# A change to a kernel

A Trainium2 kernel in raw Bass. Each change is traced through the code before it is run; then its result is given, and at the end why.

## The inputs

From the reference program:

~~~python
kernel_name = 'mk_macaron_d1_jaxref_r8_f735e7'
_drawn_inputs = setup_inputs
def setup_inputs(seed: int=0):
    np.random.seed(seed)
    _w = jnp.asarray
    def _L0_attn_setup():
        import jax, jax.numpy as jnp
        import numpy as np
        D_MODEL = 128
        N_HEADS = 16
        D_HEAD = D_MODEL // N_HEADS
        EPS = 1e-06
        B, N = (1, 256)
        def _phi(x):
            return jax.nn.elu(x) + 1.0
        def _split_heads(y, b, n):
            return y.reshape(b, n, N_HEADS, D_HEAD).transpose(0, 2, 1, 3)
        key = jax.random.key(seed)
        ks = jax.random.split(key, 10)
        s = 1.0 / np.sqrt(D_MODEL)
        return {'x': jax.random.normal(ks[0], (B, N, D_MODEL), dtype=jnp.float32), 'mask': jnp.tril(jnp.ones((N, N), dtype=bool)), 'Wq': jax.random.normal(ks[1], (D_MODEL, D_MODEL), dtype=jnp.float32) * s, 'bq': jax.random.normal(ks[2], (D_MODEL,), dtype=jnp.float32) * s, 'Wk': jax.random.normal(ks[3], (D_MODEL, D_MODEL), dtype=jnp.float32) * s, 'bk': jax.random.normal(ks[4], (D_MODEL,), dtype=jnp.float32) * s, 'Wv': jax.random.normal(ks[5], (D_MODEL, D_MODEL), dtype=jnp.float32) * s, 'bv': jax.random.normal(ks[6], (D_MODEL,), dtype=jnp.float32) * s, 'Wo': jax.random.normal(ks[7], (D_MODEL, D_MODEL), dtype=jnp.float32) * s, 'bo': jax.random.normal(ks[8], (D_MODEL,), dtype=jnp.float32) * s}
    _L0_attn_in = _L0_attn_setup()
    def _L0_ffn_setup():
        import jax, jax.numpy as jnp
        import numpy as np
        NUM_EXPERTS = 8
        TOP_K = 2
        B, S, D, DF = (4, 256, 128, 512)
        key = jax.random.key(seed)
        ks = jax.random.split(key, 5)
        scale_in = 1.0 / np.sqrt(D)
        scale_ff = 1.0 / np.sqrt(DF)
        return {'x': jax.random.normal(ks[0], (B, S, D), dtype=jnp.float32), 'Wg': jax.random.normal(ks[1], (D, NUM_EXPERTS), dtype=jnp.float32) * scale_in, 'W1': jax.random.normal(ks[2], (NUM_EXPERTS, D, DF), dtype=jnp.float32) * scale_in, 'b1': jnp.zeros((NUM_EXPERTS, DF), dtype=jnp.float32), 'W2': jax.random.normal(ks[3], (NUM_EXPERTS, DF, D), dtype=jnp.float32) * scale_ff, 'b2': jnp.zeros((NUM_EXPERTS, D), dtype=jnp.float32)}
    _L0_ffn_in = _L0_ffn_setup()
    _d = {'L0_attn_x': _L0_attn_in['x'], 'L0_attn_mask': _L0_attn_in['mask'], 'L0_attn_Wq': _L0_attn_in['Wq'], 'L0_attn_bq': _L0_attn_in['bq'], 'L0_attn_Wk': _L0_attn_in['Wk'], 'L0_attn_bk': _L0_attn_in['bk'], 'L0_attn_Wv': _L0_attn_in['Wv'], 'L0_attn_bv': _L0_attn_in['bv'], 'L0_attn_Wo': _L0_attn_in['Wo'], 'L0_attn_bo': _L0_attn_in['bo'], 'L0_ffn_Wg': _L0_ffn_in['Wg'], 'L0_ffn_W1': _L0_ffn_in['W1'], 'L0_ffn_b1': _L0_ffn_in['b1'], 'L0_ffn_W2': _L0_ffn_in['W2'], 'L0_ffn_b2': _L0_ffn_in['b2']}
    _x0 = _d['L0_attn_x']
    _d['L0_attn_x'] = jax.random.normal(jax.random.fold_in(jax.random.key(seed), 1), (1, 2048, 128), dtype=_x0.dtype)
    del _x0
    return _d
def setup_inputs(seed=0):
    import zlib
    import numpy as np
    out = dict(_drawn_inputs(seed))
    spreads = {'L0_ffn_b1': (0.0, 0.1), 'L0_ffn_b2': (0.0, 0.1)}
    factors = {'L0_attn_bq': 22.089, 'L0_attn_bk': 26.072, 'L0_attn_Wq': 3.116}
    for name, (base, spread) in spreads.items():
        noise = np.random.default_rng([zlib.crc32(name.encode()), seed]).standard_normal(out[name].shape)
        drawn = base * np.exp(spread * noise) if base else spread * noise
        out[name] = jnp.asarray(drawn.astype(out[name].dtype))
    for name, factor in factors.items():
        out[name] = (out[name] * factor).astype(out[name].dtype)
    return out
~~~

## The kernel

This version passes the check below. Parts that the changes do not touch are left out, as marked.

~~~python
from contextlib import ExitStack
import concourse.bass as bass
from concourse import mybir
F32 = mybir.dt.float32
F32R = mybir.dt.float32r
BF16 = mybir.dt.bfloat16
I32 = mybir.dt.int32
U32 = mybir.dt.uint32
ALU = mybir.AluOpType
ACT = mybir.ActivationFunctionType
AX = mybir.AxisListType
P = 128
RING = 3
def at_least(eng, sem, value):
    if isinstance(value, int) and value <= 0:
        return
    eng.wait_ge(sem, value)
def macaron_kernel(nc, x_d, xT_d, Wa, ba, Wo, Wg, W1b, W2, b2, out_d):
    D, T = xT_d.shape
    E, DF = W2.shape[0], W2.shape[1]
    H, DH = 16, D // 16
    NT = T // P
    FC = DF // P
    TOPK = 2
    NL = TOPK * T // P
    NS = NL + E - 1
    QD = 3 * D
    VE = DH + 1
    LN_EPS, ATT_EPS = 1e-5, 1e-6
    CH = 4
    WARM_GATE = (4, 5)
    ACT_NORMS = 10
    WARM_COUNTS, WARM_HOTS, WARM_INVERSE, WARM_EXPERTS, WARM_PREFIX = 8, 4, 4, 8, 8
    NC = NT // CH
    KT = TOPK * NT
    HOTS = ((0, 8), (8, 15), (15, 22))
    ACT_HOTS = ((22, 27), (27, 32))
    GATHERS = 6
    WEIGHTS = 6
    PLACES = 2
    ITEM_STEPS = 21
    assert D == P and NS % RING == 0 and GATHERS % RING == 0 and WEIGHTS % RING == 0 and T & (T - 1) == 0
    with ExitStack() as ctx:
        def sb(name, shape, dt=F32):
            return ctx.enter_context(nc.sbuf_tensor(name, shape, dt))
        def sem(name):
            return ctx.enter_context(nc.semaphore(name))
        banks = ctx.enter_context(nc.psum_tensor("banks", [P, 8, 512], F32))
        ident = sb("ident", [P, P])
        blank = sb("blank", [P, 4 * P], BF16)
        tri = sb("tri", [P, P])
# ... lines 52 to 55 left out
        before = sb("before", [P, E, E])
# ... lines 57 to 100 left out
        gate_x = sb("gate_x", [P, NT, E])
# ... lines 102 to 104 left out
        std_mid = sb("std_mid", [P, NT])
# ... lines 106 to 156 left out
        h_act = sb("h_act", [P, RING, DF])
        y_back = sb("y_back", [P, TOPK, NT, P])
        xg = y_back[:, :, :, :].rearrange("p k t d -> p (k t) d")
        y_sum = y_back[:, :, :, :].rearrange("p k t d -> p (k t d)")
        diag = sb("diag", [P, NT, P])
        xa = sb("xa", [P, 2, P])
        xaT = sb("xaT", [P, 2, P])
        neg = sb("neg", [P, 2, 2 * P])
        expo = sb("expo", [P, 2, 2 * P])
        qk = sb("qk", [P, 2, 2 * P])
        vx = sb("vx", [P, 2, VE, H])
        qT = sb("qT", [P, 2, P])
        kv = sb("kv", [P, 2, DH, P])
        state = sb("state", [P, H * VE])
        state_raw = sb("state_raw", [P, H * VE])
        prod = sb("prod", [P, VE * P])
        local = sb("local", [P, VE, H])
        nd = sb("nd", [P, VE, H])
        den = sb("den", [P, H])
        rden = sb("rden", [P, H])
        merged = sb("merged", [P, 2, P])
        mT = sb("mT", [P, 2, P])
        xn_rows = [nc.dram_tensor(f"xn_rows{f}", [T, D], F32).ap() for f in range(2)]
        y_rows = [nc.dram_tensor(f"y_rows{f}", [TOPK * T, D], F32).ap() for f in range(2)]
        x_in = [sem(f"x_in{c}") for c in range(NC)]
        wg_in, w2_in, b2_in, attn_in = map(sem, ("wg_in", "w2_in", "b2_in", "attn_in"))
        w1b_in = [sem(f"w1b_in{r}") for r in range(WEIGHTS)]
        experts_ready, expert_w_ready = sem("experts_ready"), sem("expert_w_ready")
        w_all_ready, w_allT_ps, w_allT_sb = map(
            sem, ("w_all_ready", "w_allT_ps", "w_allT_sb"))
        half_ready, diag_ready, mix_ps, x_mid = map(sem, ("half_ready", "diag_ready", "mix_ps", "x_mid"))
        const_step, consts, blank_ready = sem("const_step"), sem("consts"), sem("blank_ready")
        center_ready, fold_ps, fold_sb, bo_added = map(sem, ("center_ready", "fold_ps", "fold_sb", "bo_added"))
        shift_step = sem("shift_step")
        out_in, gate_ps, gate_sb, gate_x_sb, gate_m_sb = map(
            sem, ("out_in", "gate_ps", "gate_sb", "gate_x_sb", "gate_m_sb"))
        dve_step = sem("dve_step")
        spread_ready, std_ready, shift_ready = sem("spread_ready"), sem("std_ready"), sem("shift_ready")
# ... lines 195 to 199 left out
        chosen_ready, counts_ps, before_ps = sem("chosen_ready"), sem("counts_ps"), sem("before_ps")
        stats_ready = sem("stats_ready")
        att_var, att_rstd, ln3_root, ln3_step, ln3_ready = map(
            sem, ("att_var", "att_rstd", "ln3_root", "ln3_step", "ln3_ready"))
        hi_ready = sem("hi_ready")
        inter_ps = sem("inter_ps")
        hot_ready, back_ps, table_ready = sem("hot_ready"), sem("back_ps"), sem("table_ready")
        lo_ready, off_ready, act_hot_ready = sem("lo_ready"), sem("off_ready"), sem("act_hot_ready")
        gap_ready, gap_exp_ready = sem("gap_ready"), sem("gap_exp_ready")
        gathered = [sem(f"gathered{r}") for r in range(GATHERS)]
        scattered = sem("scattered")
        xg_ps, xg_sb, h_ps, h_biased, h_gelu = map(sem, ("xg_ps", "xg_sb", "h_ps", "h_biased", "h_gelu"))
        y_ps, y_sb = map(sem, ("y_ps", "y_sb"))
        y_loaded = [[sem(f"y_loaded{k}_{c}") for c in range(NC)] for k in range(TOPK)]
        xa_sb, xa_ps, xaT_sb, qkv_ps = map(sem, ("xa_sb", "xa_ps", "xaT_sb", "qkv_ps"))
        neg_sb, exp_sb, v_sb, phi_sb = map(sem, ("neg_sb", "exp_sb", "v_sb", "phi_sb"))
        qT_ps, qT_sb, kv_sb, prefix_ps = map(sem, ("qT_ps", "qT_sb", "kv_sb", "prefix_ps"))
        state_ps, state_sb, raw_sb = map(sem, ("state_ps", "state_sb", "raw_sb"))
        prod_sb, local_sb, nd_sb, den_sb, rden_sb = map(sem, ("prod_sb", "local_sb", "nd_sb", "den_sb", "rden_sb"))
        merged_sb, m_ps, mT_sb, proj_ps, x_attn = map(sem, ("merged_sb", "m_ps", "mT_sb", "proj_ps", "x_attn"))
        x_final, out_stored = sem("x_final"), sem("out_stored")
        item_step, tiles_ready, zeroed = sem("item_step"), sem("tiles_ready"), sem("zeroed")
        xg_bank = banks[:, 0, 0:P]
        def y_bank(r): return banks[:, 5 + r, 0:P]
        def h_bank(r): return banks[:, 2 + r, :]
        w_allT_bank = banks[:, 1, 0:P]
        def mix_bank(c): return banks[:, (1, 2, 0, 3)[c], :]
        PARTS = (((0, NT // 2), (NT // 2, NT)), ((0, NT - 1), (NT - 1, NT)))
        def logit_bank(k): return banks[:, (6, 0)[k], 0:NT * (E + 1)]
        def parts_done(f, k):
            return len(PARTS[0]) * f + k + 1
        before_bank = banks[:, 7, 0:NT * E]
        count_bank = banks[:, 1, 0:E]
        back_bank = banks[:, 0, 0:2 * NL]
        prefix_bank = banks[:, 0:3, 0:VE // 3 * P]
        qkv_bank = banks[:, 4, 0:QD + E]
        xa_bank, qT_bank = banks[:, 5, 0:P], banks[:, 5, P:2 * P]
        gate_bank = banks[:, 5, 0:2 * E]
        inter_bank = banks[:, 3, 0:H * VE]
        proj_bank, m_bank = banks[:, 6, 0:P + E], banks[:, 6, 2 * P:3 * P]
        state_bank = banks[:, 7, 0:H * VE]
        def uses(r, ring, n):
            return (n - 1 - r) // ring + 1
        block = ctx.enter_context(nc.Block())
        @block.sync
        def _(sp):
# ... lines 246 to 248 left out
            for c in range(NC):
                sp.dma_start(x[:, c * CH:(c + 1) * CH, :], x_d[:, c * CH:(c + 1) * CH, :]).then_inc(x_in[c], 16)
            sp.dma_start(w_attn[:, 0:QD + P], Wa).then_inc(attn_in, 16)
            sp.dma_start(bias[:, :], ba).then_inc(attn_in, 16)
            sp.dma_start(w_out[:, :], Wo).then_inc(out_in, 16)
# ... lines 254 to 268 left out
                def stage(i, r):
                    e = sp.value_load(expert_i[P - 1:P, bass.ds(i, 1)], min_val=0, max_val=E - 1)
                    at_least(sp, h_ps, base + i - WEIGHTS + 1)
                    at_least(sp, h_biased, base + i - WEIGHTS + 1)
                    sp.dma_start(w1b[:, r, :], W1b[bass.ds(e, 1), :, :].rearrange("a p n -> (a p) n")).then_inc(w1b_in[r], 16)
# ... lines 274 to 292 left out
        def _(pool):
            g = nc.gpsimd
            g.memset(center[:, :], -1.0 / D).then_inc(const_step, 1)
            g.memset(wg_mid[:, E:E + 1], 1.0 / D).then_inc(mid_sb, 1)
            g.memset(eps[:, :], LN_EPS).then_inc(const_step, 1)
            pool.wait_ge(const_step, 2)
            g.affine_select(out=center[:, :], in_=center[:, :], compare_op=ALU.not_equal, fill=1.0 - 1.0 / D, base=0,
                            pattern=[[-1, P]], channel_multiplier=1).then_inc(center_ready, 1)
            g.memset(ident[:, :], 0.0).then_inc(const_step, 1)
            g.memset(tri[:, :], 1.0).then_inc(const_step, 1)
            g.memset(strict_bf[:, :], 1.0).then_inc(const_step, 1)
            g.memset(before[:, :, :], 1.0).then_inc(const_step, 1)
            g.memset(upto[:, :, :], 1.0).then_inc(const_step, 1)
            g.memset(head_mask[:, :, :], 1.0).then_inc(const_step, 1)
            pool.wait_ge(const_step, 8)
            g.memset(ones_bf[:, :], 1.0).then_inc(consts, 1)
            g.affine_select(out=strict_bf[:, :], in_=strict_bf[:, :], compare_op=ALU.is_ge, fill=0.0, base=-1,
                            pattern=[[1, P]], channel_multiplier=-1).then_inc(consts, 1)
            g.affine_select(out=before[:, :, :], in_=before[:, :, :], compare_op=ALU.is_ge, fill=0.0, base=-1,
                            pattern=[[1, E], [-1, E]], channel_multiplier=0).then_inc(consts, 1)
            g.affine_select(out=upto[:, :, :], in_=upto[:, :, :], compare_op=ALU.is_ge, fill=0.0, base=0,
                            pattern=[[1, E], [-1, E]], channel_multiplier=0).then_inc(consts, 1)
            flt = dict(allow_small_or_imprecise_dtypes=True)
            g.iota(slot_no[:, :], pattern=[[1, NS]], base=0, channel_multiplier=0, **flt).then_inc(consts, 1)
            g.iota(lane_no[:, :], pattern=[[1, P]], base=0, channel_multiplier=0, **flt).then_inc(consts, 1)
            g.iota(tile_no[:, :, :], pattern=[[1, NT], [0, NL]], base=0, channel_multiplier=0, **flt).then_inc(consts, 1)
            g.iota(own_lane[:, :], pattern=[[P, TOPK]], base=0, channel_multiplier=1, **flt).then_inc(consts, 1)
            g.affine_select(out=tri[:, :], in_=tri[:, :], compare_op=ALU.is_ge, fill=0.0, base=0,
                            pattern=[[1, P]], channel_multiplier=-1).then_inc(consts, 1)
            g.affine_select(out=ident[:, :], in_=ident[:, :], compare_op=ALU.not_equal, fill=1.0, base=0,
                            pattern=[[-1, P]], channel_multiplier=1).then_inc(consts, 1)
            g.memset(per_feature[:, :], 1.0 / D).then_inc(consts, 1)
            g.affine_select(out=head_mask[:, :, :], in_=head_mask[:, :, :], compare_op=ALU.is_ge, fill=0.0, base=0,
                            pattern=[[0, VE], [-DH, H]], channel_multiplier=1).then_inc(const_step, 1)
            pool.wait_ge(const_step, 9)
            g.affine_select(out=head_mask[:, :, :], in_=head_mask[:, :, :], compare_op=ALU.is_ge, fill=0.0,
                            base=DH - 1, pattern=[[0, VE], [DH, H]], channel_multiplier=-1).then_inc(consts, 1)
            g.memset(minus_half[:, :], -0.5).then_inc(const_step, 1)
            g.memset(halves_scale[:, :, 0], -0.5).then_inc(const_step, 1)
            g.memset(halves_scale[:, :, 1], 1.0 / D).then_inc(const_step, 1)
            g.memset(quarter[:, :], 0.25).then_inc(const_step, 1)
            pool.wait_ge(const_step, 13)
            g.memset(vx[:, :, :, :], 1.0).then_inc(consts, 1)
            g.memset(state[:, :], 0.0).then_inc(consts, 1)
            pool.wait_ge(rstd_ready, 1)
            for t in range(ACT_NORMS, NT):
                pool.wait_ge(x_in[t // CH], 16)
                g.tensor_scalar(xn[:, t, :], x[:, t, :], neg_mean[:, t:t + 1], rstd[:, t:t + 1],
                                ALU.add, ALU.mult).then_inc(xn_pool, 1)
            def ffn_moves(f):
                pool.wait_ge(xn_stored, 16 * NC * (f + 1))
                pool.wait_ge(table_ready, f + 1)
                lag = 18
                for n in range(NL + lag):
                    if n < NL:
                        at_least(pool, xg_ps, NL * f + n - GATHERS + 1)
                        g.indirect_dma_start(
                            out=xg[:, n, :], out_offset=None, in_=xn_rows[f][:, :],
                            in_offset=bass.IndirectOffsetOnAxis(ap=src_row[:, n:n + 1], axis=0),
                        ).then_inc(gathered[n % GATHERS], 16)
                    i = n - lag
                    if i >= 0:
                        pool.wait_ge(y_sb, NS * f + i + E)
                        g.indirect_dma_start(
                            out=y_rows[f][:, :],
                            out_offset=bass.IndirectOffsetOnAxis(ap=pair_row[:, i:i + 1], axis=0),
                            in_=xg[:, i, :], in_offset=None,
                        ).then_inc(scattered, 16)
            def reciprocal_root(k):
                a, b = k * CH, (k + 1) * CH
                pool.wait_ge(att_var, min(k, 1) + 1)
                g.tensor_tensor(rstd[:, a:b], var[:, a:b], minus_half[:, a:b], ALU.pow).then_inc(att_rstd, 1)
            ffn_moves(0)
            reciprocal_root(0)
            def outer(i):
                r = i % 2
                pool.wait_ge(phi_sb, i + 1)
                pool.wait_ge(v_sb, i + 1)
                at_least(pool, prefix_ps, i - 1)
                k4 = qk[:, r, P:2 * P].rearrange("p (h d) -> p h d", h=H).unsqueeze(1).to_broadcast([P, DH, H, DH])
                v4 = vx[:, r, 0:DH, :].unsqueeze(3).to_broadcast([P, DH, H, DH])
                o4 = kv[:, r, :, :].rearrange("p e (h d) -> p e h d", h=H)
                g.tensor_tensor(o4, k4, v4, ALU.mult).then_inc(kv_sb, 1)
            def ln3_moments(b):
                t = b * CH
                pool.wait_ge(stats_ready, NT + t + CH)
                at_least(pool, ln3_ready, b)
                st = stats[:, t:t + CH, :]
                g.tensor_tensor(halves_3[:, :, :], st[:, :, 1:3], st[:, :, 4:6], ALU.add).then_inc(ln3_step, 1)
                g.tensor_tensor(apart_3[:, :], st[:, :, 1], st[:, :, 4], ALU.subtract).then_inc(ln3_step, 1)
                pool.wait_ge(ln3_step, b * 7 + 2)
                g.tensor_tensor(halves_3[:, :, :], halves_3[:, :, :], halves_scale[:, :, :], ALU.mult).then_inc(ln3_step, 1)
                g.tensor_tensor(apart_quarter_3[:, :], apart_3[:, :], quarter[:, :], ALU.mult).then_inc(ln3_step, 1)
                pool.wait_ge(ln3_step, b * 7 + 4)
                g.tensor_tensor(apart_3[:, :], apart_3[:, :], apart_quarter_3[:, :], ALU.mult).then_inc(ln3_step, 1)
                g.tensor_tensor(var_3[:, :], halves_3[:, :, 1], eps[:, :], ALU.add).then_inc(ln3_step, 1)
                pool.wait_ge(ln3_step, b * 7 + 6)
                g.tensor_tensor(var_3[:, :], var_3[:, :], apart_3[:, :], ALU.add).then_inc(ln3_step, 1)
            def ln3_roots(b):
                t = b * CH
                pool.wait_ge(ln3_step, b * 7 + 7)
                g.tensor_tensor(rstd_3[:, t:t + CH], var_3[:, :], minus_half[:, 0:CH], ALU.pow).then_inc(ln3_root, 1)
                pool.wait_ge(ln3_root, b + 1)
                g.tensor_tensor(shift_3[:, t:t + CH], halves_3[:, :, 0], rstd_3[:, t:t + CH], ALU.mult).then_inc(ln3_ready, 1)
            def add_bo(j):
                pool.wait_ge(xa_sb, 2 * j + 2)
                x2 = x[:, 2 * j:2 * j + 2, :]
                g.tensor_tensor(x2, x2, w_fold[:, QD + E:].unsqueeze(1).to_broadcast([P, 2, P]), ALU.add).then_inc(bo_added, 1)
            def own_heads(i):
                pool.wait_ge(raw_sb, i + 1)
                pool.wait_ge(inter_ps, i + 1)
                g.tensor_tensor(state[:, :], state_raw[:, :], head_mask[:, :, :].rearrange("p e h -> p (e h)"),
                                ALU.mult).then_inc(state_sb, 1)
            for i in range(NT):
# ... lines 407 to 409 left out
                if i == 0:
                    pool.wait_ge(fold_sb, 1)
                if i % 2 == 0:
                    add_bo(i // 2)
# ... lines 414 to 424 left out
        def _(act):
            s = nc.scalar
            def ffn(f):
                if f == 0:
# ... lines 429 to 439 left out
                    act.wait_ge(spread_ready, NT)
                    s.activation(std[:, :], spread[:, :], ACT.Sqrt, scale=1.0 / D, bias=eps[:, 0:1]).then_inc(std_ready, 1)
                    act.wait_ge(rstd_ready, 1)
                    for t in range(ACT_NORMS):
                        s.activation(xn[:, t, :], x[:, t, :], ACT.Identity, bias=shift[:, t:t + 1],
                                     scale=rstd[:, t:t + 1]).then_inc(xn_ready, 1)
                act.wait_ge(lo_ready, f + 1)
                first = ACT_HOTS[0][0]
                for k, (a, b) in enumerate(ACT_HOTS):
# ... lines 449 to 452 left out
                    s.activation(lo_hot[:, a:b, :], off[:, a - first:b - first, :], ACT.Relu, scale=-1.0,
                                 bias=tri[:, P - 1:P]).then_inc(act_hot_ready, 1)
                if f == 0:
                    act.wait_ge(fold_ps, 2)
                    s.copy(w_fold[:, 0:QD], banks[:, 4, 0:QD])
                    s.copy(w_fold[:, QD + E:], banks[:, 4, QD:]).then_inc(fold_sb, 1)
                    act.wait_ge(gate_ps, 1)
                    s.copy(w_fold[:, QD:QD + E], wg_mid[:, 0:E]).then_inc(gate_sb, 1)
                    s.copy(w_attn[:, QD + P:], gate_bank[:, 0:E]).then_inc(gate_sb, 1)
                    s.copy(gate_const[:, :], gate_bank[:, E:]).then_inc(gate_sb, 1)
                s.activation(warm[:, f, 0:1], tri[:, 0:1], ACT.Exp)
# ... lines 464 to 467 left out
                def rows(n):
                    act.wait_ge(xg_ps, NL * f + n + 1)
                    s.copy(xgT[:, n * P:(n + 1) * P], xg_bank).then_inc(xg_sb, 1)
                    s.activation(y_sum[:, n * P:(n + 1) * P], ident[:, :], ACT.Copy, scale=0.0).then_inc(zeroed, 1)
                def step(i, r, lead=True):
                    if lead:
                        rows(i + 2)
                    act.wait_ge(h_biased, base + i + 1)
                    at_least(act, y_ps, base + i - RING + 1)
                    s.activation(h_act[:, r, :], h_pre[:, r, :], ACT.Gelu_apprx_tanh).then_inc(h_gelu, 1)
                def weights(t):
                    s.activation(diag[:, t, :], ident[:, :], ACT.Copy, scale=half_w[:, 0, t:t + 1]).then_inc(diag_ready, 1)
                rows(0)
                rows(1)
# ... lines 482 to 492 left out
                if f == 0:
                    s.activation(warm[:, f, 2:3], tri[:, 0:1], ACT.Exp)
            ffn(0)
            def norm_3(t):
                act.wait_ge(ln3_ready, t // CH + 1)
                s.activation(xn[:, t, :], x[:, t, :], ACT.Identity,
                             bias=shift_3[:, t:t + 1], scale=rstd_3[:, t:t + 1]).then_inc(xn_ready, 1)
            def gate_out(i):
                act.wait_ge(proj_ps, i + 1)
                if i + 1 < NT:
                    act.wait_ge(x_attn, i + 1)
                s.activation(gate_m[:, i, :], proj_bank[:, P:], ACT.Copy).then_inc(gate_m_sb, 1)
            def norm(i):
                if i % CH == 0:
                    act.wait_ge(shift_ready, i // CH + 1)
                at_least(act, xa_ps, i - 1)
                s.activation(xa[:, i % 2, :], x[:, i, :], ACT.Identity,
                             bias=shift[:, i:i + 1], scale=rstd[:, i:i + 1]).then_inc(xa_sb, 1)
            def pre(i):
                r = i % 2
                act.wait_ge(xa_ps, i + 1)
                at_least(act, qkv_ps, i - 1)
                s.copy(xaT[:, r, :], xa_bank).then_inc(xaT_sb, 1)
                act.wait_ge(qkv_ps, i + 1)
                at_least(act, exp_sb, i - 1)
                s.activation(neg[:, r, :], qkv_bank[:, 0:2 * P], ACT.Relu, scale=-1.0).then_inc(neg_sb, 1)
                at_least(act, kv_sb, i - 1)
                at_least(act, state_ps, i - 1)
                s.copy(vx[:, r, 0:DH, :], qkv_bank[:, 2 * P:QD].rearrange("p (h d) -> p d h", h=H)).then_inc(v_sb, 1)
                s.activation(gate_x[:, i, :], qkv_bank[:, QD:], ACT.Copy, scale=std_mid[:, i:i + 1]).then_inc(gate_x_sb, 1)
                act.wait_ge(neg_sb, i + 1)
                at_least(act, phi_sb, i - 1)
                s.activation(expo[:, r, :], neg[:, r, :], ACT.Exp, scale=-1.0).then_inc(exp_sb, 1)
            def post(i):
                act.wait_ge(m_ps, i + 1)
                at_least(act, proj_ps, i - 1)
                s.copy(mT[:, i % 2, :], m_bank).then_inc(mT_sb, 1)
            act.wait_ge(consts, 14)
            norm(0)
            norm(1)
            pre(0)
            pre(1)
            norm(2)
            NORM_LAG = 2 * CH + 3
            for i in range(NT):
                act.wait_ge(qT_ps, i + 1)
                at_least(act, inter_ps, i - 1)
                s.copy(qT[:, i % 2, :], qT_bank).then_inc(qT_sb, 1)
                if i:
                    post(i - 1)
                if i + 2 < NT:
                    pre(i + 2)
# ... lines 545 to 560 left out
        def _(dve):
            v = nc.vector
            steps = [0]
            def link(ins):
                steps[0] += 1
                ins.then_inc(dve_step, 1)
                dve.wait_ge(dve_step, steps[0])
            def variance(a, b, done):
# ... lines 569 to 572 left out
                link(v.tensor_tensor(m_dif[:, a:b], me, mo, ALU.subtract))
                v.tensor_scalar(mean[:, a:b], m_sum[:, a:b], 0.5, None, ALU.mult).then_inc(dve_step, 1)
                steps[0] += 1
                link(v.scalar_tensor_tensor(out=v_dif[:, a:b], in0=m_dif[:, a:b], scalar=0.25, in1=m_dif[:, a:b],
                                            op0=ALU.mult, op1=ALU.mult))
                link(v.scalar_tensor_tensor(out=v_dif[:, a:b], in0=v_sum[:, a:b], scalar=1.0 / D, in1=v_dif[:, a:b],
                                            op0=ALU.mult, op1=ALU.add))
                v.tensor_scalar(var[:, a:b], v_dif[:, a:b], LN_EPS, None, ALU.add).then_inc(done, 1)
            def attention_shift(k):
                a, b = k * CH, (k + 1) * CH
                dve.wait_ge(att_rstd, k + 1)
                v.scalar_tensor_tensor(out=shift[:, a:b], in0=mean[:, a:b], scalar=-1.0, in1=rstd[:, a:b],
                                       op0=ALU.mult, op1=ALU.mult).then_inc(shift_step, 1)
                v.tensor_tensor(std_mid[:, a:b], var[:, a:b], rstd[:, a:b], ALU.mult).then_inc(shift_step, 1)
                dve.wait_ge(shift_step, 2 * (k + 1))
                v.tensor_scalar(shift[:, a:b], shift[:, a:b], 1.0, None, ALU.add).then_inc(shift_ready, 1)
            def all_pairs(a, b):
                n = b - a
                for e in range(E):
                    if e:
                        v.tensor_tensor(beats[:, a:b, e, 0:e], logit[:, a:b, 0:e],
                                        logit[:, a:b, e:e + 1].to_broadcast([P, n, e]), ALU.is_ge).then_inc(dve_step, 1)
                    v.tensor_tensor(beats[:, a:b, e, e:E], logit[:, a:b, e:E],
                                    logit[:, a:b, e:e + 1].to_broadcast([P, n, E - e]), ALU.is_gt).then_inc(dve_step, 1)
                steps[0] += 2 * E - 1
            def ranks(a, b):
                link(v.tensor_reduce(rank[:, a:b, :], beats[:, a:b, :, :], AX.X, ALU.add))
                v.tensor_scalar(chosen[:, a:b, :], rank[:, a:b, :], float(TOPK), None, ALU.is_lt).then_inc(chosen_ready, 1)
            def gate_first():
                for k, (a, b) in enumerate(PARTS[0]):
                    dve.wait_ge(logits_ps, k + 1)
                    raw = logit_bank(k).rearrange("p (t e) -> p t e", t=NT)
                    link(v.tensor_copy(logit[:, a:b, :], raw[:, a:b, 0:E]))
                    v.tensor_scalar(neg_mean[:, a:b], raw[:, a:b, E], -1.0, None, ALU.mult).then_inc(mean_ready, 1)
                    all_pairs(a, b)
                    dve.wait_ge(dve_step, steps[0])
                    ranks(a, b)
            def gate_second():
                last = NT - 1
                dve.wait_ge(gate_sb, 3)
                dve.wait_ge(gate_x_sb, NT)
                link(v.tensor_tensor(gate_x[:, :, :], gate_x[:, :, :],
                                     gate_const[:, :].unsqueeze(1).to_broadcast([P, NT, E]), ALU.add))
# ... lines 616 to 618 left out
                dve.wait_ge(gate_m_sb, NT)
                v.tensor_tensor(logit[:, last, :], gate_x[:, last, :], gate_m[:, last, :], ALU.add).then_inc(dve_step, 1)
                steps[0] += 1
                residual(last)
# ... lines 623 to 633 left out
            def gate_and_route(f):
                gate_second() if f else gate_first()
                v.tensor_scalar(is_rank[:, 0, :, :], rank[:, :, :], 0.0, None, ALU.is_equal).then_inc(dve_step, 1)
                steps[0] += 1
                link(v.tensor_scalar(is_rank[:, 1, :, :], rank[:, :, :], 1.0, None, ALU.is_equal))
# ... lines 639 to 649 left out
                with nc.allow_low_precision(reason="whole numbers below 2 ** 24, summed in float32"):
                    link(v.tensor_reduce(pos_i[:, :], picked[:, :, :, :].rearrange("p k t e -> p (k t) e"),
                                         AX.X, ALU.add))
                v.tensor_scalar(hi_i[:, :], pos_i[:, :], 7, None, ALU.logical_shift_right).then_inc(dve_step, 1)
                steps[0] += 1
                link(v.tensor_scalar(lo_i[:, :], pos_i[:, :], P - 1, None, ALU.bitwise_and))
# ... lines 656 to 661 left out
                def item(ins):
                    done[0] += 1
                    ins.then_inc(item_step, 1)
                def hot(k):
                    a, b = HOTS[k]
                    v.tensor_tensor(lo_hot[:, a:b, :], lane_no[:, :].unsqueeze(1).to_broadcast([P, b - a, P]),
                                    lo_i[:, a:b].unsqueeze(2).to_broadcast([P, b - a, P]),
                                    ALU.is_equal).then_inc(hot_ready, 1)
# ... lines 670 to 708 left out
                dve.wait_ge(item_step, done[0])
                v.tensor_scalar(expert_i[:, :], expert_no[:, :], float(E - 1), None, ALU.min).then_inc(experts_ready, 1)
                v.tensor_scalar(place[:, :, 1], expert_no[:, :], float(E - 1), float(DF), ALU.min,
                                ALU.mult).then_inc(expert_w_ready, 1)
# ... lines 713 to 754 left out
            def experts(f):
                base = NS * f
                def hidden(i, r, q):
                    dve.wait_ge(h_ps, base + i + 1)
                    at_least(dve, h_gelu, base + i - RING + 1)
                    v.tensor_tensor(h_pre[:, r, :].rearrange("p (c n) -> p c n", c=FC),
                                    h_bank(r).rearrange("p (c n) -> p c n", c=FC),
                                    w1b[:, q, DF:DF + FC].unsqueeze(2).to_broadcast([P, FC, P]),
                                    ALU.add).then_inc(h_biased, 1)
                def output(i, r):
                    col = dve.value_load(place[P - 1:P, bass.ds(i, 1), 0], min_val=0, max_val=(NL - 1) * P)
                    dve.wait_ge(y_ps, base + i + 1)
                    dve.wait_ge(zeroed, NL * f + (min(i, NL - 1) if isinstance(i, int) else i) + 1)
                    at_least(dve, y_sb, base + i)
                    total = y_sum[:, bass.ds(col, P)]
                    v.scalar_tensor_tensor(out=total, in0=y_bank(r), scalar=own_item[:, bass.ds(i, 1)], in1=total,
                                           op0=ALU.mult, op1=ALU.add).then_inc(y_sb, 1)
                dve.wait_ge(tiles_ready, f + 1)
                def step(i, q):
                    if not isinstance(i, int) or i < NS:
                        hidden(i, q % RING, q)
                    if not isinstance(i, int) or i >= 2:
                        output(i - 2, (q - 2) % RING)
                loops = (NL - 1) // WEIGHTS
                for i in range(WEIGHTS):
                    step(i, i)
                with dve.Fori(1, loops) as j:
                    for q in range(WEIGHTS):
                        step(j * WEIGHTS + q, q)
                for i in range(loops * WEIGHTS, NS + 2):
                    step(i, i % WEIGHTS)
            def phi(i):
                dve.wait_ge(exp_sb, i + 1)
                at_least(dve, local_sb, i - 1)
                at_least(dve, kv_sb, i - 1)
                at_least(dve, state_ps, i - 1)
                v.scalar_tensor_tensor(out=qk[:, i % 2, :], in0=qkv_bank[:, 0:2 * P], scalar=0.0, in1=expo[:, i % 2, :],
                                       op0=ALU.max, op1=ALU.add).then_inc(phi_sb, 1)
            def combine(f):
                def moments_2(c):
                    dve.wait_ge(x_mid, (c + 1) * CH)
                    for t in range(c * CH, (c + 1) * CH):
                        v.bn_stats(stats[:, t, :], x[:, t, :]).then_inc(stats_ready, 1)
                for c in range(NC):
# ... lines 799 to 811 left out
                    if f == 0 and c == NC - 2:
                        phi(0)
                if f == 0:
                    dve.wait_ge(stats_ready, NT)
# ... lines 816 to 820 left out
            def attend(i):
                r = i % 2
                dve.wait_ge(prefix_ps, i + 1)
                at_least(dve, local_sb, i)
                q4 = qk[:, r, 0:P].unsqueeze(1).unsqueeze(1).to_broadcast([P, 3, VE // 3, P])
                v.tensor_tensor(prod[:, :].rearrange("p (b e n) -> p b e n", b=3, n=P),
                                prefix_bank.rearrange("p b (e n) -> p b e n", n=P), q4, ALU.mult).then_inc(prod_sb, 1)
                dve.wait_ge(prod_sb, i + 1)
                at_least(dve, nd_sb, i)
                v.tensor_reduce(local[:, :, :].rearrange("p e h -> p (e h)"),
                                prod[:, :].rearrange("p (g d) -> p g d", d=DH), AX.X, ALU.add).then_inc(local_sb, 1)
                dve.wait_ge(local_sb, i + 1)
                dve.wait_ge(inter_ps, i + 1)
                v.tensor_tensor(nd[:, :, :].rearrange("p e h -> p (e h)"), inter_bank,
                                local[:, :, :].rearrange("p e h -> p (e h)"), ALU.add).then_inc(nd_sb, 1)
                if i:
                    residual(i - 1)
                dve.wait_ge(nd_sb, i + 1)
                v.tensor_scalar(den[:, :], nd[:, DH, :], ATT_EPS, None, ALU.add).then_inc(den_sb, 1)
                dve.wait_ge(den_sb, i + 1)
                v.reciprocal(rden[:, :], den[:, :]).then_inc(rden_sb, 1)
                if i:
                    moments(i - 1)
                dve.wait_ge(rden_sb, i + 1)
                at_least(dve, m_ps, i - 1)
                v.tensor_tensor(merged[:, r, :].rearrange("p (h d) -> p d h", h=H), nd[:, 0:DH, :],
                                rden[:, :].unsqueeze(1).to_broadcast([P, DH, H]), ALU.mult).then_inc(merged_sb, 1)
                if i + 1 < NC:
                    attention_shift(i + 1)
            def residual(i):
                dve.wait_ge(bo_added, i // 2 + 1)
                dve.wait_ge(proj_ps, i + 1)
                v.tensor_tensor(x[:, i, :], proj_bank[:, 0:P], x[:, i, :], ALU.add).then_inc(x_attn, 1)
            def moments(i):
                dve.wait_ge(x_attn, i + 1)
                v.bn_stats(stats[:, i, :], x[:, i, :]).then_inc(stats_ready, 1)
            for i in range(NT):
                if i + 1 < NT:
                    phi(i + 1)
                attend(i)
            gate_and_route(1)
            experts(1)
            combine(1)
        @block.tensor
        def _(pe):
            mm = nc.tensor.matmul
            def keep_warm(n, bank=6):
                for _ in range(n):
                    mm(banks[:, bank, :], blank[:, 0:P], blank[:, :], start=True, stop=True)
            pe.wait_ge(blank_ready, 1)
            keep_warm(WARM_GATE[0])
            def gate():
                def logits(k):
                    a, b = PARTS[0][k]
                    for t in range(a, b):
                        if t % CH == 0:
                            pe.wait_ge(xT_in[t // CH], 16)
                        last = mm(logit_bank(k)[:, t * (E + 1):(t + 1) * (E + 1)], xnT[:, t * P:(t + 1) * P],
                                  wg_mid[:, :], start=True, stop=True)
                    last.then_inc(logits_ps, 1)
                pe.wait_ge(center_ready, 1)
                pe.wait_ge(wg_in, 16)
                mm(banks[:, 1, 0:E], center[:, :], wg[:, :], start=True, stop=True).then_inc(fold_ps, 1)
                keep_warm(WARM_GATE[1])
                pe.wait_ge(mid_sb, 2)
# ... lines 886 to 888 left out
            def fold():
                pe.wait_ge(attn_in, 16 * 2)
                mm(banks[:, 4, 0:QD], per_feature[:, :], bias[:, 0:QD], start=True, stop=False)
                mm(banks[:, 4, 0:QD], center[:, :], w_attn[:, 0:QD], start=False, stop=True)
                mm(banks[:, 4, QD:], tri[0:1, :], bias[:, QD:], start=True, stop=True).then_inc(fold_ps, 1)
                pe.wait_ge(out_in, 16)
                mm(gate_bank[:, 0:E], w_out[:, 0:P], wg_mid[:, 0:E], start=True, stop=True)
                mm(gate_bank[:, E:], w_out[:, P:], wg_mid[:, 0:E], start=True, stop=True).then_inc(gate_ps, 1)
            def route(f):
                for k, (a, b) in enumerate(PARTS[f]):
# ... lines 899 to 908 left out
                mm(before_bank, strict_bf[:, :], chosen[:, :, :].rearrange("p t e -> p (t e)"),
                   start=False, stop=True, skip_group_check=True).then_inc(before_ps, 1)
                if f == 0:
                    fold()
# ... lines 913 to 927 left out
            def experts(f):
# ... lines 929 to 935 left out
                def places(i):
                    n = min(PLACES, NS - i)
                    _, v = nc.values_load_multi_w_load_instructions(
                        place[P - 1:P, i:i + n, :].rearrange("p i a -> p (i a)"), engines=[mybir.EngineType.PE],
                        min_val=0, max_val=(NL - 1) * P,
                        skip_runtime_bounds_check_because="the table is clamped where it is written")
                    for k in range(n):
                        at[i + k] = v[2 * k], nc.s_assert_within(v[2 * k + 1], 0, (E - 1) * DF, skip_runtime_bounds_check_because="the table is clamped where it is written")
                at = {}
                def hidden(i):
                    r, q = i % RING, i % WEIGHTS
                    pe.wait_ge(w1b_in[q], 16 * (i // WEIGHTS + 1 + uses(q, WEIGHTS, NS) * f))
                    pe.wait_ge(xg_sb, NL * f + min(i, NL - 1) + 1)
                    at_least(pe, h_biased, base + i - RING + 1)
                    for c in range(FC):
                        last = mm(h_bank(r)[:, c * P:(c + 1) * P], w1b[:, q, c * P:(c + 1) * P], xgT[:, bass.ds(at[i][0], P)],
                                  start=True, stop=True)
                    last.then_inc(h_ps, 1)
                def output(i, r):
                    col = at[i][1]
                    pe.wait_ge(h_gelu, base + i + 1)
                    at_least(pe, y_sb, base + i - RING + 1)
                    for c in range(FC):
                        last = mm(y_bank(r), h_act[:, r, c * P:(c + 1) * P], w2[:, bass.ds(col + c * P, P)],
                                  start=(c == 0), stop=(c == FC - 1))
                    last.then_inc(y_ps, 1)
                def transposed_rows(n):
                    r = n % GATHERS
                    pe.wait_ge(gathered[r], 16 * (n // GATHERS + 1 + uses(r, GATHERS, NL) * f))
                    at_least(pe, xg_sb, NL * f + n)
                    pe.transpose(xg_bank, xg[:, n, :], ident[:, :]).then_inc(xg_ps, 1)
                def step(i):
                    if i + 2 < NL:
                        transposed_rows(i + 2)
                    if i + 1 < NS:
                        hidden(i + 1)
                    if i + 2 < NS and (i + 2) % PLACES == 0:
                        places(i + 2)
                    if i:
                        output(i - 1, (i - 1) % RING)
# ... lines 976 to 979 left out
                def mix_start(c):
                    rows = slice(c * CH * E, (c + 1) * CH * E)
                    mm(mix_bank(c), w_allT[rows, :], b2_blk[rows, :], start=True, stop=False, skip_group_check=True)
                    for t in range(c * CH, (c + 1) * CH):
                        mm(mix_bank(c)[:, (t % CH) * P:(t % CH + 1) * P], ident[:, :], x[:, t, :],
                           start=False, stop=False, skip_group_check=True)
                step(0)
                pe.wait_ge(w_all_ready, f + 1)
# ... lines 988 to 998 left out
                pe.wait_ge(diag_ready, NT * (f + 1))
            def mix(f, c):
                pe.wait_ge(y_loaded[0][c], 16 * (f + 1))
                for t in range(c * CH, (c + 1) * CH):
                    last = mm(mix_bank(c)[:, (t % CH) * P:(t % CH + 1) * P], diag[:, t, :], y_back[:, 0, t, :],
                              start=False, stop=True, skip_group_check=True)
                last.then_inc(mix_ps, 1)
            gate()
            route(0)
            experts(0)
            wqkv = w_fold[:, 0:QD + E]
            def turn_x(i):
                pe.wait_ge(xa_sb, i + 1)
                at_least(pe, xaT_sb, i)
                at_least(pe, qT_sb, i - 1)
                pe.transpose(xa_bank, xa[:, i % 2, :], ident[:, :]).then_inc(xa_ps, 1)
            def project(i):
                at_least(pe, phi_sb, i)
                at_least(pe, exp_sb, i)
                pe.wait_ge(xaT_sb, i + 1)
                mm(qkv_bank, xaT[:, i % 2, :], wqkv, start=True, stop=True).then_inc(qkv_ps, 1)
            def turn_m(i):
                pe.wait_ge(merged_sb, i + 1)
                at_least(pe, x_attn, i)
                at_least(pe, gate_m_sb, i)
                pe.transpose(m_bank, merged[:, i % 2, :], ident[:, :]).then_inc(m_ps, 1)
            def out_proj(i):
                pe.wait_ge(mT_sb, i + 1)
                mm(proj_bank, mT[:, i % 2, :], w_attn[:, QD:], start=True, stop=True).then_inc(proj_ps, 1)
            def attn(i):
                r = i % 2
                lead = i + 2 < NT
                pe.wait_ge(phi_sb, i + 1)
                pe.wait_ge(xaT_sb, min(i + 2, NT))
                pe.transpose(qT_bank, qk[:, r, 0:P], ident[:, :]).then_inc(qT_ps, 1)
                if i == 0:
                    keep_warm(WARM_PREFIX)
                    pe.wait_ge(x_mid, NT)
                pe.wait_ge(kv_sb, i + 1)
                at_least(pe, prod_sb, i)
                n = VE // 3
                for b in range(2):
                    mm(prefix_bank[:, b, :], tri[:, :], kv[:, r, b * n:(b + 1) * n, :].rearrange("p e n -> p (e n)"),
                       start=True, stop=True)
                mm(prefix_bank[:, 2, 0:2 * P], tri[:, :], kv[:, r, 2 * n:, :].rearrange("p e n -> p (e n)"),
                   start=True, stop=True)
                mm(prefix_bank[:, 2, 2 * P:], tri[:, :], qk[:, r, P:2 * P], start=True, stop=True).then_inc(prefix_ps, 1)
                if i:
                    turn_m(i - 1)
                if lead:
                    turn_x(i + 2)
                pe.wait_ge(qT_sb, i + 1)
                if i:
                    pe.wait_ge(state_sb, i)
                at_least(pe, nd_sb, i)
                mm(inter_bank, qT[:, r, :], state[:, :], start=True, stop=True).then_inc(inter_ps, 1)
                if i:
                    out_proj(i - 1)
                if lead:
                    project(i + 2)
                if i + 1 < NT:
                    mm(state_bank, qk[:, r, P:2 * P], vx[:, r, :, :].rearrange("p e h -> p (e h)"),
                       start=(i == 0), stop=True, skip_group_check=True).then_inc(state_ps, 1)
            for c in range(NC - 1):
                mix(0, c)
            pe.wait_ge(y_sb, NS)
            pe.wait_ge(gate_sb, 3)
            turn_x(0)
            project(0)
            mix(0, NC - 1)
            turn_x(1)
            project(1)
            for i in range(NT):
                attn(i)
# ... lines 1073 to 1078 left out
_INS = ['x_tiles', 'x_T', 'W_attn', 'b_attn', 'W_out', 'L0_ffn_Wg', 'W1b', 'L0_ffn_W2', 'b2_blk']
def kernel(**inputs):
# ... lines 1081 to 1083 left out
    from concourse.bass_utils import run_bass_kernel_spmd as _run
    nc = _bacc.Bacc("TRN2", target_bir_lowering=False, num_devices=1)
    W1, b1 = _np.asarray(inputs['L0_ffn_W1']), _np.asarray(inputs['L0_ffn_b1'])
    E, D, DF = W1.shape
    inputs['W1b'] = _np.concatenate([W1, b1.reshape(E, DF // P, P).transpose(0, 2, 1)], axis=2)
    x, b2 = _np.asarray(inputs['L0_attn_x']), _np.asarray(inputs['L0_ffn_b2'])
    NT, CH = x.shape[1] // P, P // (4 * E)
# ... lines 1091 to 1101 left out
    for name in _INS:
        a = _np.ascontiguousarray(inputs[name])
        arrays[f"in_{name}"] = a
        args.append(nc.dram_tensor(f"in_{name}", a.shape, _mybir.dt.from_np(a.dtype), kind="ExternalInput").ap())
    shape = inputs['L0_attn_x'].shape
    out = nc.dram_tensor("out_0", shape, _mybir.dt.float32, kind="ExternalOutput").ap()
# ... lines 1108 to 1111 left out
~~~

## The check

Each version is built for the chip and then run in the instruction-level simulator with its race detector on. The run must end, and the outputs must be finite and agree with the reference within bounds. A version can fail by a data race, a semaphore race, a deadlock, NaN or inf, wrong values, a read of memory that it has not written, or a refusal by the build. The simulator fills memory that was never written with NaN and refuses most reads of bytes that still belong to an earlier tile. The race detector takes semaphore waits and drains, with what follows from them, as order. Queue order serves between TensorE's matmuls and transposes, except in the row-tile case below; on another engine it does not order a compute instruction's write after an earlier compute instruction's read, whatever the distance. It also counts as data races, when nothing orders them, two engines on one PSUM bank and 32-partition quadrant, reads included; two matmuls from different row tiles of one tiling mode into one bank and quadrant; and two Pool instructions in which different Q7 cores both read or both write the same 16 partitions, the cores being counted from each operand's start partition. A wait on an engine's compute instruction covers its earlier compute instructions. Most reads of SBUF or PSUM bytes last written under another tensor's name are refused, padding included.

## Change 1, to the kernel above

~~~diff
--- before.py
+++ after.py
@@ -172,7 +172,7 @@
         prod = sb("prod", [P, VE * P])
         local = sb("local", [P, VE, H])
         nd = sb("nd", [P, VE, H])
-        den = sb("den", [P, H])
+        eps_row = sb("eps_row", [1, H])
         rden = sb("rden", [P, H])
         merged = sb("merged", [P, 2, P])
         mT = sb("mT", [P, 2, P])
@@ -215,7 +215,7 @@
         neg_sb, exp_sb, v_sb, phi_sb = map(sem, ("neg_sb", "exp_sb", "v_sb", "phi_sb"))
         qT_ps, qT_sb, kv_sb, prefix_ps = map(sem, ("qT_ps", "qT_sb", "kv_sb", "prefix_ps"))
         state_ps, state_sb, raw_sb = map(sem, ("state_ps", "state_sb", "raw_sb"))
-        prod_sb, local_sb, nd_sb, den_sb, rden_sb = map(sem, ("prod_sb", "local_sb", "nd_sb", "den_sb", "rden_sb"))
+        prod_sb, local_sb, nd_sb, rden_sb = map(sem, ("prod_sb", "local_sb", "nd_sb", "rden_sb"))
         merged_sb, m_ps, mT_sb, proj_ps, x_attn = map(sem, ("merged_sb", "m_ps", "mT_sb", "proj_ps", "x_attn"))
         x_final, out_stored = sem("x_final"), sem("out_stored")
         item_step, tiles_ready, zeroed = sem("item_step"), sem("tiles_ready"), sem("zeroed")
@@ -327,11 +327,12 @@
             pool.wait_ge(const_step, 9)
             g.affine_select(out=head_mask[:, :, :], in_=head_mask[:, :, :], compare_op=ALU.is_ge, fill=0.0,
                             base=DH - 1, pattern=[[0, VE], [DH, H]], channel_multiplier=-1).then_inc(consts, 1)
+            g.memset(eps_row[:, :], ATT_EPS).then_inc(const_step, 1)
             g.memset(minus_half[:, :], -0.5).then_inc(const_step, 1)
             g.memset(halves_scale[:, :, 0], -0.5).then_inc(const_step, 1)
             g.memset(halves_scale[:, :, 1], 1.0 / D).then_inc(const_step, 1)
             g.memset(quarter[:, :], 0.25).then_inc(const_step, 1)
-            pool.wait_ge(const_step, 13)
+            pool.wait_ge(const_step, 14)
             g.memset(vx[:, :, :, :], 1.0).then_inc(consts, 1)
             g.memset(state[:, :], 0.0).then_inc(consts, 1)
             pool.wait_ge(rstd_ready, 1)
@@ -519,10 +520,10 @@
                 at_least(act, kv_sb, i - 1)
                 at_least(act, state_ps, i - 1)
                 s.copy(vx[:, r, 0:DH, :], qkv_bank[:, 2 * P:QD].rearrange("p (h d) -> p d h", h=H)).then_inc(v_sb, 1)
-                s.activation(gate_x[:, i, :], qkv_bank[:, QD:], ACT.Copy, scale=std_mid[:, i:i + 1]).then_inc(gate_x_sb, 1)
                 act.wait_ge(neg_sb, i + 1)
                 at_least(act, phi_sb, i - 1)
                 s.activation(expo[:, r, :], neg[:, r, :], ACT.Exp, scale=-1.0).then_inc(exp_sb, 1)
+                s.activation(gate_x[:, i, :], qkv_bank[:, QD:], ACT.Copy, scale=std_mid[:, i:i + 1]).then_inc(gate_x_sb, 1)
             def post(i):
                 act.wait_ge(m_ps, i + 1)
                 at_least(act, proj_ps, i - 1)
@@ -836,9 +837,9 @@
                 if i:
                     residual(i - 1)
                 dve.wait_ge(nd_sb, i + 1)
-                v.tensor_scalar(den[:, :], nd[:, DH, :], ATT_EPS, None, ALU.add).then_inc(den_sb, 1)
-                dve.wait_ge(den_sb, i + 1)
-                v.reciprocal(rden[:, :], den[:, :]).then_inc(rden_sb, 1)
+                v.reciprocal(rden[:, :], nd[:, DH, :]).then_inc(rden_sb, 1)
+                if i + 2 < NT:
+                    phi(i + 2)
                 if i:
                     moments(i - 1)
                 dve.wait_ge(rden_sb, i + 1)
@@ -854,9 +855,8 @@
             def moments(i):
                 dve.wait_ge(x_attn, i + 1)
                 v.bn_stats(stats[:, i, :], x[:, i, :]).then_inc(stats_ready, 1)
+            phi(1)
             for i in range(NT):
-                if i + 1 < NT:
-                    phi(i + 1)
                 attend(i)
             gate_and_route(1)
             experts(1)
@@ -1014,7 +1014,7 @@
                 pe.transpose(xa_bank, xa[:, i % 2, :], ident[:, :]).then_inc(xa_ps, 1)
             def project(i):
                 at_least(pe, phi_sb, i)
-                at_least(pe, exp_sb, i)
+                at_least(pe, gate_x_sb, i)
                 pe.wait_ge(xaT_sb, i + 1)
                 mm(qkv_bank, xaT[:, i % 2, :], wqkv, start=True, stop=True).then_inc(qkv_ps, 1)
             def turn_m(i):
@@ -1051,7 +1051,9 @@
                 if i:
                     pe.wait_ge(state_sb, i)
                 at_least(pe, nd_sb, i)
-                mm(inter_bank, qT[:, r, :], state[:, :], start=True, stop=True).then_inc(inter_ps, 1)
+                mm(inter_bank, qT[:, r, :], state[:, :], start=True, stop=False, skip_group_check=True)
+                mm(inter_bank[:, DH * H:], tri[0:1, :], eps_row[:, :], start=False, stop=True,
+                   skip_group_check=True).then_inc(inter_ps, 1)
                 if i:
                     out_proj(i - 1)
                 if lead:
~~~

### Trace

1. Hunks, in the diff's order:
   - `den` [P, H] goes; `eps_row` [1, H] comes.
   - Semaphore `den_sb` goes.
   - Pool gets `g.memset(eps_row...)` on `const_step`, and the wait 13 becomes 14.
   - In ACT's `pre`, the `gate_x` activation (reads bank 4, columns QD to QD+E) moves from before the `expo` activation to after it.
   - In DVE's `attend`, the `den` add and its wait go. `reciprocal` reads `nd[:, DH, :]`, and `phi(i + 2)` is called there.
   - `phi(1)` now precedes the DVE loop; `phi(i + 1)` leaves it.
   - In PE's `project`, the wait on `exp_sb` becomes one on `gate_x_sb`.
   - In `attn`, a K=1 matmul adds `eps_row` into columns 128 to 143 of `inter_bank` (bank 3), and `inter_ps` moves onto it.

2. `const_step` count. The two first memsets give 2, six more give 8, and the head-mask select gives 9. Five memsets then give 14, which equals the new wait. The earlier waits 2, 8 and 9 keep their counts. `consts` still reaches 14: eleven increments through `per_feature`, then the second head-mask select, `vx` and `state`. Waits on `const_step` in omitted lines cannot be judged.

3. Is `eps_row` written before PE reads it? The memset precedes `pool.wait_ge(const_step, 14)`, and `outer(0)` comes later on Pool and increments `kv_sb`. `attn(0)` runs `pe.wait_ge(kv_sb, i + 1)` ahead of the inter matmul, which orders the read. `tri` row 0 is kept where j - 0 >= 0, so all 128 entries are 1.0 and every output row gets 1e-6.

4. Accumulation in bank 3. The first matmul has start=True and writes 9*16 = 144 columns, setting their bits. The second has start=False over columns 128 to 143, so it adds, as the Trainium skill's PSUM page describes. Nothing else writes the bank between them. Both operands start at partition 0, giving row tile start 0. K is 128 and then 1; the printed `fold` has the same pair of K values into bank 4, but there on disjoint columns. Here the second matmul adds onto the first one's output in TensorE queue order, and the PSUM page says PSUM writes land in issue order. The `inter_ps` increment sits on the later matmul, so `nd` sees both.

5. Denominator. `nd[:, DH, :]` is now inter + eps + local, against inter + local then + eps before. That is only a rounding difference. `dve.wait_ge(nd_sb, i + 1)` stands ahead of the reciprocal, and `rden_sb` stands ahead of `merged`. The overwrite of `rden` at i+1 follows DVE waits on `prod_sb`, `local_sb` and `nd_sb` of i+1, whose instructions come after `merged` of i, so it is ordered.

6. Does the earlier `phi` overwrite a live `qk` slot? `phi(2)` in `attend(0)` writes slot 0.
   - The `prod` read of item 0 is covered by `at_least(dve, local_sb, 1)`.
   - `outer(0)` is covered by `kv_sb` 1.
   - The transpose, prefix and state reads of item 0 are covered by `state_ps` 1.
   
   For a middle item, `phi(9)` in `attend(7)` needs `local_sb` 8, `kv_sb` 8 and `state_ps` 8. For the last, `attend(13)` calls `phi(15)` and needs 14 of each. The slot is free each time.

7. Can it deadlock?
   - `phi(2)` waits for `exp_sb` 3, from `pre(2)` in ACT iteration 0.
   - `pre(2)` needs `turn_x(2)` and `project(2)` in `attn(0)`.
   - `project(2)` needs `phi_sb` 2, given by `phi(1)` before the loop, and `gate_x_sb` 2, given by `pre(1)`.
   - `pre(2)` also needs `state_ps` 1, issued at the end of `attn(0)` and independent of `phi(2)`.
   
   For i=7, `project(9)` in `attn(7)` needs `phi_sb` 9, from `phi(8)` in `attend(6)`. The preceding `out_proj(6)` needs `merged_sb` 7, also from `attend(6)`. No cycle appears.

8. Is bank 4 safe against the next projection? `project(i)` now waits for `phi_sb` i and `gate_x_sb` i. The `gate_x` activation is the last instruction in `pre(i - 1)` that reads bank 4, so its completion covers the relu, v and exp instructions. ACT's reads and DVE's read all finish before the overwrite.

9. Is bank 4 safe between ACT and DVE? `qkv_bank` is `banks[:, 4, 0:QD + E]`, 392 fp32 columns in one 2 KiB bank, all 128 partitions. `phi(i)` reads `qkv_bank[:, 0:2 * P]` on DVE after `dve.wait_ge(exp_sb, i + 1)`. Previously ACT issued `gate_x` before the exp, so exp completion covered every ACT read of the bank. Now the ACT sequence is exp, which increments `exp_sb`, then `s.activation(gate_x[:, i, :], qkv_bank[:, QD:], ...)`, which reads bank 4. The columns are disjoint, but the PSUM page reports collisions per bank and quadrant even for ACT and DVE reads at disjoint columns.

10. Does another wait order the pair? The case i=2 is wholly printed on the deciding side.
    - `phi(2)` waits for `exp_sb` 3, `local_sb` 1, `kv_sb` 1 and `state_ps` 1.
    - The `state_ps` 1 matmul follows `project(2)`, which waits only for `gate_x_sb` 2, that is `gate_x(1)`.
    - Earlier in `attend(0)`, `prefix_ps` 1 and `inter_ps` 1 depend on `qT_sb` 1, which ACT issues before `pre(2)`.
    - `exp_sb` 3 precedes `gate_x(2)` in ACT order, so it says nothing about it.
    
    In the other direction, `gate_x(2)` does not wait for `phi_sb` 3: inside `pre(2)` the wait is `phi_sb` 1.

    The pair is therefore unordered both ways. In time, both become ready as exp finishes, so overlap is also likely. `phi(1)`, issued before the loop, has the same shape: `exp_sb` 2 does not cover `gate_x(1)`. `phi(0)` has it too, subject to omitted `combine` lines.

11. Weighing. The epsilon matmul, the `qk` reuse and the progress of the loops all close. The ACT read by `gate_x(i)` and the DVE read by `phi(i)` of bank 4 are ordered by no wait, for nearly every item. The value and NaN outcomes have no source in the printed lines. The forecast is a data race of the PSUM bank kind, met at the first `phi` of the attention phase.

Verdict before the run: it fails with a data race (chance of passing: 4 in 100).

### Result

The version failed with a data race.

~~~text
PsumBankConflict: PSUM bank conflict (core 0): DVE READ(banks) and the earlier Activation READ(banks) both use PSUM bank 4, partitions 0-31, and nothing orders them: the earlier instruction is Activation instruction #177 and engine DVE is only synchronized with Activation instructions through #176.
Prior Instruction I-1759 : ACT Activation out=[dt.float32@gate_x_set:[[128, 128], [1, 8]]] in=[dt.float32@banks_set+2432:[[4096, 128], [1, 8]], 0, dt.float32@std_mid_set:[[16, 128], [1, 1]], 0] func=ActivationFunctionType.Copy  update:S[gate_x_sb]++1
Current Instruction I-3157 : DVE TensorScalarPtr wait:S[exp_sb]>=1 out=[dt.float32@qk_set:[[512, 128], [1, 256]]] in=[dt.float32@banks_set+2048:[[4096, 128], [1, 256]], 0, dt.float32@expo_set:[[512, 128], [1, 256]]] op0=AluOpType.max reverse0=False op1=AluOpType.add reverse1=False apply_transpose=False is_tensor_scalar_addr=False is_scalar_tensor_tensor=True is_tensor_tensor_scan=False negate_second_output=False  update:S[phi_sb]++1
  Fil
~~~

## Trying a fix

Steps 9 and 10 found this: DVE's `phi` read of `banks`, bank 4, waits only for `exp_sb` >= 1. Activation #176 is that `exp`; #177 is the `gate_x` read at +2432, moved behind it. The message names `phi(0)`; later items share the slip. It is cut after `Fil`.

~~~diff
--- before.py
+++ after.py
@@ -786,5 +786,5 @@
                     step(i, i % WEIGHTS)
             def phi(i):
-                dve.wait_ge(exp_sb, i + 1)
+                dve.wait_ge(gate_x_sb, i + 1)
                 at_least(dve, local_sb, i - 1)
                 at_least(dve, kv_sb, i - 1)
~~~

`gate_x_sb` i+1 completes after every bank 4 read of `pre(i)`, and it covers `exp` too, so `expo` is ready for `phi(i)`. The next ACT read of the bank follows `qkv_ps`, which follows `phi_sb`. `gate_x(i)` has no wait of its own after `exp`, so no cycle is added. The epsilon matmul, the earlier `phi` and waits in left-out lines are the remaining risk. Chance of passing: 88 in 100.

The patched version passed the check.

The run confirms the cure: `gate_x_sb` at i + 1 covers `gate_x(i)` and, through ACT's order, `expo`. The wait adds only the order that bank 4 needs. It gives up the chance of `phi(i)` starting right after the exp, before `gate_x(i)` is done. The epsilon matmul and the earlier `phi(i + 2)` passed along with it, neither tested alone; the patched version was not run on a chip.

## Why change 1 failed

The deciding rule is that two engines on one PSUM bank and quadrant need an order even for two reads of disjoint columns. It is in the check and in the Trainium skill's PSUM page. Before the change `gate_x` stood before `expo` on ACT, so the count of `exp_sb` covered it. That page reports `PSUM_COLLISION` and wrong data on trn2 for overlapping ScalarE and VectorE reads, so a chip would be harmed whenever the two reads overlap (not run).

The trace in hindsight. The forecast was right, and steps 9 and 10 decided it. Step 4 is wrong about `fold`: `bias` is paired with `tri[0:1, :]`, so it has one partition, and the first two matmuls there have K of 1 and then 128 on the same columns 0 to QD; only the third is on other columns. Step 10 is wrong in saying that `project(2)` "waits only for `gate_x_sb` 2": it also waits for `phi_sb` 2 and `xaT_sb` 3, but neither covers `gate_x(2)`. Step 10 is also wrong in saying that `prefix_ps` 1 depends on `qT_sb` 1: in `attn(0)` the prefix matmuls come before `pe.wait_ge(qT_sb, i + 1)`, and only `inter_ps` 1 depends on it. None of these slips touches the verdict. The open doubts on the K=1 epsilon matmul, the earlier `phi(i + 2)` and the loops' progress are settled for the simulator, because the patched version keeps all three; on a chip they are not run. Steps 2 and 10 noted left-out lines, for `const_step` and `combine`; the printed `combine` lines do show the `phi(0)` call, and the verdict did not need the rest.

To carry over. When a read of a PSUM bank is moved past the instruction whose semaphore releases another engine onto that bank, check that some wait still orders it against the other engine's access in the same quadrant, even if both only read and their columns are disjoint.
